# A change to a kernel

A Trainium2 kernel in Tile. Each change is traced through the code before it is run; then its result is given, and at the end why.

## The inputs

From the reference program:

~~~python
kernel_name = 'mk_decoder_postln_d1_seqx_r4_0be323'
~~~

The reference program's inputs, by name, type and shape:

~~~text
x: float32 [16, 256, 256]
ctx_1024: float32 [16, 256, 256]
L0_attn_A: float32 [256]
L0_attn_B: float32 [256, 256]
L0_attn_W: float32 [256, 256]
L0_attn_b: float32 [256]
L0_xattn_Wq: float32 [256, 256]
L0_xattn_bq: float32 [256]
L0_xattn_Wk: float32 [256, 256]
L0_xattn_bk: float32 [256]
L0_xattn_Wv: float32 [256, 256]
L0_xattn_bv: float32 [256]
L0_xattn_Wo: float32 [256, 256]
L0_xattn_bo: float32 [256]
L0_ffn_router_w1: float32 [256, 128]
L0_ffn_router_w2: float32 [128, 16]
L0_ffn_w1: float32 [16, 256, 512]
L0_ffn_w2: float32 [16, 256, 512]
L0_ffn_w3: float32 [16, 512, 256]
~~~

## The kernel

This version passes the check below. Parts that the changes do not touch are left out, as marked.

~~~python
from contextlib import ExitStack
import concourse.bass as bass
import concourse.tile as tile
from concourse import mybir
from concourse.masks import make_identity
from concourse._compat import with_exitstack
F32 = mybir.dt.float32
F32R = mybir.dt.float32r
I32 = mybir.dt.int32
U32 = mybir.dt.uint32
AF = mybir.ActivationFunctionType
ALU = mybir.AluOpType
AX = mybir.AxisListType
PSUM = bass.MemoryType.PSUM
DRAM = bass.MemoryType.DRAM
P = 128
B, S, D = 16, 256, 256
H, DK = 16, 16
WINDOW = 50
E, DFF, RH = 16, 512, 128
CAP = 64
HALF = P // E
PAIRS = B // 2
EPS = 1e-5
# ... lines 25 to 34 stand in the diff
    while live:
        for g in list(live):
            try:
                next(g)
            except StopIteration:
                live.remove(g)
def chain(*gens):
    for g in gens:
        yield from g
@with_exitstack
def decoder_layer(ctx: ExitStack, tc: tile.TileContext, a: dict, out: bass.AP):
    nc = tc.nc
    const = ctx.enter_context(tc.tile_pool(name="const", bufs=1))
    small = ctx.enter_context(tc.tile_pool(name="small", bufs=4))
    dram = ctx.enter_context(tc.tile_pool(name="dram", bufs=1, space=DRAM))
    keep = ctx.enter_context(tc.tile_pool(name="keep", bufs=1))
    ps_m = ctx.enter_context(tc.tile_pool(name="ps_m", bufs=2, space=PSUM))
# ... lines 52 to 57 stand in the diff
    ident = const.tile([P, P], F32, name="ident")
    make_identity(nc, ident)
    identr = const.tile([P, P], F32R, name="identr")
    dve.tensor_copy(identr, ident)
    neghalf = const.tile([P, 4], F32, name="neghalf")
    pool.memset(neghalf, -0.5)
    mask = const.tile([P, 164], F32, name="mask")
    pool.memset(mask, 0.0)
    for half in range(2):
        rows = mask[64 * half : 64 * half + 64]
        for sign in (1, -1):
            pool.affine_select(
                out=rows, in_=rows, pattern=[[sign, 164]], compare_op=ALU.is_ge,
# ... lines 71 to 76 stand in the diff
    idx_g = const.tile([P, E, PAIRS], I32, name="idx_g")
    wgt = const.tile([P, E, PAIRS], F32, name="wgt")
    x2d = [dram.tile([2 * S, D], F32, name=f"x2d_{j}") for j in range(PAIRS)]
    accd = [dram.tile([2 * S, D], F32, name=f"accd_{j}") for j in range(PAIRS)]
    def layernorm(dst, y, n, name, last=False):
        st = small.tile([P, n, 6], F32, tag="st", name=f"st_{name}")
        mv = small.tile([P, n, 2], F32, tag="mv", name=f"mv_{name}")
        for c in range(n):
            dve.bn_stats(st[:, c, :], y[:, c, :])
            dve.bn_aggr(mv[:, c, :], st[:, c, :])
        ve = small.tile([P, n], F32, tag="ve", name=f"ve_{name}")
        pool.tensor_scalar(ve, mv[:, :, 1], EPS, None, ALU.add)
        rstd = small.tile([P, n], F32, tag="rstd", name=f"rstd_{name}")
        pool.tensor_tensor(rstd, ve, neghalf[:, :n], ALU.pow)
        if last:
            shift = small.tile([P, n], F32, tag="shift", name=f"shift_{name}")
            dve.scalar_tensor_tensor(shift, mv[:, :, 0], -1.0, rstd, ALU.mult, ALU.mult)
        for c in range(n):
            if last:
                act.activation(
                    dst[:, c, :], y[:, c, :], AF.Identity, bias=shift[:, c : c + 1],
                    scale=rstd[:, c : c + 1],
                )
            else:
                dve.tensor_scalar(
                    dst[:, c, :], y[:, c, :], mv[:, c, 0:1], rstd[:, c : c + 1],
# ... lines 103 to 127 stand in the diff
        rope = wf.tile([P, 2, 2, DK], F32, name="rope")
        WoT = wa.tile([P, 2, 2, D], F32R, name="WoT")
# ... lines 130 to 140 stand in the diff
            if b >= B:
                return
            xt, xT, ct = (
                io.tile([P, 2, D], F32, tag=n, name=f"{n}_{b}") for n in ("xt", "xT", "ct")
            )
            nc.sync.dma_start(xT, a["xT"][b].rearrange("(k p) s -> p k s", p=P))
            nc.sync.dma_start(xt, a["x"][b].rearrange("(c p) d -> p c d", p=P))
            nc.sync.dma_start(ct, a["ctxT"][b].rearrange("(k p) s -> p k s", p=P))
            loaded[b] = (xt, xT, ct)
        def heads(t):
            b, i = divmod(t, 8)
            ps = ps_h.tile([P, 2, S], F32R, tag="h", name=f"qk_{b}_{i}")
            for c in range(2):
                for n, src in enumerate((kS[b % 2], qS[b % 2])):
                    nc.tensor.transpose(
                        ps[:, n, c * P : (c + 1) * P],
                        src[:, c, 2 * i : 2 * i + 2].rearrange("p h t d -> p (h t d)"), identr,
# ... lines 158 to 274 stand in the diff
                for c in range(2):
                    nc.tensor.transpose(
# ... lines 277 to 282 stand in the diff
            for c in range(2):
                dve.bn_stats(st[:, c, :], y[:, c, :])
                dve.bn_aggr(mv[:, c, :], st[:, c, :])
            return mv
        def deviation(mv, name):
            ve = small.tile([P, 2], F32, tag="ve", name=f"ve_{name}")
            pool.tensor_scalar(ve, mv[:, :, 1], EPS, None, ALU.add)
            rstd = small.tile([P, 2], F32, tag="rstd", name=f"rstd_{name}")
            pool.tensor_tensor(rstd, ve, neghalf[:, :2], ALU.pow)
            return rstd
        def centred(dst, y, mv, rstd):
            for c in range(2):
                dve.tensor_scalar(
# ... lines 296 to 302 stand in the diff
            hf = DK // 2
            nv, t1v, t2v = (t.rearrange("p c (h d) -> p c h d", d=DK) for t in (n, t1, t2))
            cos = rope[:, :, 0, :].unsqueeze(2).to_broadcast([P, 2, H, DK])
            sin = rope[:, :, 1, :].unsqueeze(2).to_broadcast([P, 2, H, DK])
            eng.tensor_tensor(t1v, nv, cos, ALU.mult)
            yield
# ... lines 309 to 468 stand in the diff
            else:
# ... lines 470 to 476 stand in the diff
            idx = keep.tile([P, CAP], U32, tag="idx", name=f"idx_{half}")
            cur = lg
            for r in range(CAP // 8):
                at = slice(8 * r, 8 * r + 8)
                dve.max(out=top[:, at], in_=cur)
                dve.max_index(out=idx[:, at], in_max=top[:, at], in_values=cur)
                if r < CAP // 8 - 1:
                    rest = keep.tile([P, S], F32, tag="rest", name=f"rest_{half}_{r}", bufs=2)
                    dve.match_replace(
                        out=rest, in_to_replace=top[:, at], in_values=cur, imm_value=LOWEST
                    )
                    cur = rest
                step += 1
                yield step, LATE
            nm = small.tile([P, 1], F32, tag="rm", name=f"rm_{half}")
            dve.tensor_scalar(nm, top[:, 0:1], -1.0, None, ALU.mult)
            ex = keep.tile([P, S], F32, tag="rest", name=f"ex_{half}", bufs=2)
            total = small.tile([P, 1], F32, tag="rt", name=f"rt_{half}")
            act.activation(ex, lg, AF.Exp, bias=nm, accum_out=total)
            pt = keep.tile([P, CAP], F32, tag="pt", name=f"pt_{half}")
            act.activation(pt, top, AF.Exp, bias=nm)
            yield step + 1, LATE
            rt = small.tile([P, 1], F32, tag="rr", name=f"rr_{half}")
            dve.reciprocal(rt, total)
            dve.tensor_scalar(pt, pt, rt, None, ALU.mult)
            sm = small.tile([P, 1], F32, tag="rs", name=f"rs_{half}")
            dve.tensor_reduce(sm, pt, AX.X, ALU.add)
            dve.tensor_scalar(sm, sm, 1e-9, None, ALU.add)
            rs = small.tile([P, 1], F32, tag="ri", name=f"ri_{half}")
            dve.reciprocal(rs, sm)
            yield step + 2, LATE
            twice = keep.tile([P, 2, 2, CAP], F32, tag="twice", name=f"twice_{half}")
            for i in range(2):
                dve.tensor_copy(twice[:, 0, i, :], idx)
                dve.tensor_scalar(twice[:, 1, i, :], pt, rs, None, ALU.mult)
            js = slice(half * HALF // 2, (half + 1) * HALF // 2)
            for n, dst in ((0, idx_g), (1, wgt)):
                yield step + 3 + 2 * n, TENSOR
                ps = ps_m.tile([P, HALF // 2, 2, E], F32, tag="m", name=f"pi_{half}_{n}")
                nc.tensor.transpose(
                    ps.rearrange("p j i e -> p (j i e)"),
                    twice[:, n].rearrange("p i c -> p (i c)"), ident,
                )
                yield step + 4 + 2 * n, FIRST
                for i in range(2):
                    rows = slice(CAP * i, CAP * i + CAP)
                    dve.tensor_scalar(
                        dst[rows, :, js].rearrange("p e j -> p j e"), ps[rows, :, i, :],
                        second[rows] if n == 0 else 0.0, None, ALU.add,
# ... lines 526 to 591 stand in the diff
                self.gen, self.start = gen, start
                self.at = next(gen)
            def go(self, step, slot):
                while self.at == (step - self.start, slot):
                    now, self.at = self.at, next(self.gen, None)
                    if self.at is None:
# ... lines 598 to 604 stand in the diff
        for b in range(B):
            sides += [Side(front(b), start[b]), Side(front_context(b), start[b])]
            sides.append(Side(back(b), 8 * b))
            if b % HALF == HALF - 1 and b < B - 1:
                sides.append(Side(route(b // HALF), 8 * b))
        def slot(step, n):
# ... lines 611 to 633 stand in the diff
    gat = ctx.enter_context(tc.tile_pool(name="gat", bufs=4))
    wpools = [ctx.enter_context(tc.tile_pool(name=f"experts{i}", bufs=1)) for i in range(3)]
    big = ctx.enter_context(tc.tile_pool(name="big", bufs=2))
    mid = ctx.enter_context(tc.tile_pool(name="mid", bufs=3))
    ps_g = ctx.enter_context(tc.tile_pool(name="ps_g", bufs=2, space=PSUM))
    ps_x = ctx.enter_context(tc.tile_pool(name="ps_x", bufs=2, space=PSUM))
    raw_of, matrices, gathered = {}, {}, {}
    def load_expert(e):
        if e >= E:
            return
        r1 = raws.tile([P, 2, DFF], F32, tag="r1", name=f"r1_{e}")
        r2 = raws.tile([P, 2, DFF], F32, tag="r2", name=f"r2_{e}")
        r3 = raws.tile([P, 4, D], F32, tag="r3", name=f"r3_{e}")
# ... lines 647 to 650 left out
    def split_expert(e):
        if e >= E:
            return
        ws = []
        for i, r in enumerate(raw_of.pop(e)):
            w = wpools[e % 3].tile([P, 2] + list(r.shape[1:]), F32R, tag=f"w{i}", name=f"w{i}_{e}")
            ws.append(w)
            for k in range(2):
                n = r.shape[1] // 2
                at = slice(k * n, (k + 1) * n)
                split(w[:, 0, at], w[:, 1, at], r[:, at], act, dve)
                yield
        matrices[e] = ws
        load_expert(e + 2)
    def gather(e, j0, nj):
        xT = big.tile([P, 2, 2, nj * P], F32R, tag="xT", name=f"xT_{e}_{j0}")
        for h in range(nj // 2):
            ps = ps_x.tile([P, 2, 2 * P], F32, tag="x", name=f"ptr_{e}_{j0}_{h}")
            for n in range(2):
                j = j0 + 2 * h + n
                xg = gat.tile([P, D], F32, tag="xg", name=f"xg_{e}_{j}")
                pool.indirect_dma_start(
                    out=xg, out_offset=None, in_=x2d[j][:, :],
                    in_offset=bass.IndirectOffsetOnAxis(ap=idx_g[:, e, j : j + 1], axis=0),
                )
                for k in range(2):
                    nc.tensor.transpose(
                        ps[:, k, n * P : (n + 1) * P], xg[:, k * P : (k + 1) * P], ident
                    )
            at = slice(2 * h * P, 2 * (h + 1) * P)
            split(xT[:, 0, :, at], xT[:, 1, :, at], ps)
            yield
        gathered[e, j0] = xT
    def outputs(e, j0, nj, w3, hT):
        for h in range(nj // 2):
            py = ps_m.tile([P, 2, D], F32, tag="m", name=f"py_{e}_{j0}_{h}")
            for n in range(2):
                at = (2 * h + n) * P
                i = 0
                for f in range(4):
                    for l, r in PASSES:
                        nc.tensor.matmul(
                            py[:, n, :], hT[:, l, f, at : at + P], w3[:, r, f, :],
# ... lines 694 to 696 left out
            for n in range(2):
                j = j0 + 2 * h + n
                y = mid.tile([P, D], F32, tag="y", name=f"y_{e}_{j}", bufs=4)
                act.activation(y, py[:, n, :], AF.Copy, scale=wgt[:, e, j : j + 1])
                pool.indirect_dma_start(
                    out=accd[j][:, :],
                    out_offset=bass.IndirectOffsetOnAxis(ap=idx_g[:, e, j : j + 1], axis=0),
                    in_=y, in_offset=None, compute_op=ALU.add,
# ... lines 705 to 708 left out
    waiting = []
    def hidden(e, j0, nj):
        xT = gathered.pop((e, j0))
        w1, w2, w3 = matrices[e]
        cols = nj * P
        hT = big.tile([P, 2, 4, cols], F32R, tag="hT", name=f"eh_{e}_{j0}")
        for f in range(4):
            pair = []
            for w, tag in ((w1, "g"), (w2, "u")):
                ps = ps_g.tile([P, cols], F32, tag=tag, name=f"p{tag}_{e}_{j0}_{f}")
                i = 0
                for k in range(2):
                    for l, r in PASSES:
                        nc.tensor.matmul(
                            ps, w[:, l, k, f * P : (f + 1) * P], xT[:, r, k, :],
# ... lines 724 to 733 left out
            if f == 1 and waiting:
                yield from waiting.pop()
        waiting.append(outputs(e, j0, nj, w3, hT))
# ... lines 737 to 768 left out
def kernel(**inputs):
# ... lines 770 to 772 left out
    def plain(name):
        return np.ascontiguousarray(inputs[name])
    def turned(name):
# ... lines 776 to 811 left out
~~~

## The check

Each version is built for the chip and then run in the instruction-level simulator with its race detector on. The run must end, and the outputs must be finite and agree with the reference within bounds. A version can fail by a data race, a semaphore race, a deadlock, NaN or inf, wrong values, a read of memory that it has not written, or a refusal by the build. The simulator fills memory that was never written with NaN and refuses most reads of bytes that still belong to an earlier tile. Tile gives a tile its slot at its first write; tiles of one tag take their slots in the order in which the code first writes them, while other ready work may be reordered; a deadlock over slots is found when the kernel is built.

## Change 1, to the kernel above

~~~diff
--- before.py
+++ after.py
@@ -25,10 +25,8 @@
 MASKED = -float(2 ** 30)
 LOWEST = -3.0e38
 HIGHEST = 3.0e38
-AHEAD = 3
+LAG = 6
 KEYS = ((0, 114), (14, 178), (78, 242), (142, 256))
-PCOL = (0, 128 + 14, 384 + 78, 640 + 14)
-PAD = 768
 PASSES = ((0, 0), (0, 1), (1, 0))
 def run(*gens):
     live = list(gens)
@@ -52,6 +50,8 @@
     act, dve, pool = nc.scalar, nc.vector, nc.gpsimd
     def copy(eng, dst, src):
         (eng.copy if eng is act else eng.tensor_copy)(dst, src)
+    def remainder(dst, src):
+        dve.tensor_tensor(dst[:, 1], src, dst[:, 0].bitcast(F32), ALU.subtract)
     def split(hi, lo, src, hi_eng=act, lo_eng=dve):
         copy(hi_eng, hi, src)
         lo_eng.tensor_tensor(lo, src, hi.bitcast(F32), ALU.subtract)
@@ -71,6 +71,7 @@
                 fill=MASKED, base=WINDOW - sign * 50, channel_multiplier=-sign,
             )
     masks = (mask[:, 50:164], mask[:, 0:164], mask[:, 0:164], mask[:, 0:114])
+    maskT = const.tile([P, 2, 192], F32R, name="maskT")
     second = const.tile([P, 1], F32, name="second")
     pool.memset(second[:CAP], 0.0)
     pool.memset(second[CAP:], float(S))
@@ -103,25 +104,24 @@
                     ALU.subtract, ALU.mult,
                 )
     with ExitStack() as actx:
-        io = actx.enter_context(tc.tile_pool(name="io", bufs=2))
-        scr = actx.enter_context(tc.tile_pool(name="scr", bufs=2))
+        io = actx.enter_context(tc.tile_pool(name="io", bufs=1))
+        scr = actx.enter_context(tc.tile_pool(name="scr", bufs=1))
         wf = actx.enter_context(tc.tile_pool(name="wf", bufs=1))
         wa = actx.enter_context(tc.tile_pool(name="wa", bufs=1))
         ring = actx.enter_context(tc.tile_pool(name="ring", bufs=2))
-        ps_s = actx.enter_context(tc.tile_pool(name="ps_s", bufs=2, space=PSUM))
-        ps_t = actx.enter_context(tc.tile_pool(name="ps_t", bufs=2, space=PSUM))
         ps_h = actx.enter_context(tc.tile_pool(name="ps_h", bufs=1, space=PSUM))
-        ps_o = actx.enter_context(tc.tile_pool(name="ps_o", bufs=1, space=PSUM))
+        ps_s = actx.enter_context(tc.tile_pool(name="ps_s", bufs=1, space=PSUM))
+        ps_x = actx.enter_context(tc.tile_pool(name="ps_x", bufs=2, space=PSUM))
+        ps_o = actx.enter_context(tc.tile_pool(name="ps_o", bufs=2, space=PSUM))
         def tiles(where, shape, dt, n, name):
             return [where.tile(shape, dt, name=f"{name}{i}") for i in range(n)]
-        def zero(t):
-            pool.memset(t.bitcast(F32) if t.dtype == F32R else t, 0.0)
+        def fill(t, eng=pool, value=0.0):
+            eng.memset(t.bitcast(F32) if t.dtype == F32R else t, value)
         def both(t):
             return t.to_broadcast([P, 2, D])
-        BT, WT, WkT, WvT = (
-            wf.tile([P, 2, D], F32, name=f"w_{n}") for n in ("BT", "WT", "WkT", "WvT")
+        BT, WT, WkT, WvT, WqT = (
+            wf.tile([P, 2, 2, D], F32R, name=f"w_{n}") for n in ("BT", "WT", "WkT", "WvT", "WqT")
         )
-        WqT = wf.tile([P, 2, 2, D], F32R, name="w_WqT")
         b_s5, bk, bq, bo = (wf.tile([P, 1, D], F32, name=n) for n in ("b_s5", "bk", "bq", "bo"))
         ab = wf.tile([P, 2], F32, name="ab")
         abc = wf.tile([P, 2, S], F32, name="abc")
@@ -130,11 +130,22 @@
         rw1 = keep.tile([P, 2, 2, RH], F32R, name="rw1")
         rw2 = keep.tile([P, 2 * P - E], F32, name="rw2")
         v_ring = tiles(wa, [P, 2, H, 2 * DK], F32, 3, "v")
-        q_ring = tiles(wa, [P, 4, 2, 64], F32R, AHEAD + 2, "qb")
-        p_ring = tiles(wa, [P, PAD], F32, 3, "p")
+        ones = wa.tile([P, 2, 2 * DK], F32, name="ones")
+        k_ring = tiles(wa, [P, 4, S], F32R, 3, "kh")
+        q_ring = tiles(wa, [P, 4, 4, 2, 64], F32R, 3, "qh")
         qS, kS = (tiles(wa, [P, 2, H, 4, DK], F32R, 2, n) for n in ("qS", "kS"))
-        loaded, ready, placed, attended, logits = {}, {}, {}, {}, {}
-        turned, score_ps, prob_ps, probs, sums = {}, {}, {}, {}, {}
+        plain = scr.tile([P, 2, 192], F32, tag="kn", name="plain_mask")
+        pool.memset(plain, 0.0)
+        for c in range(2):
+            for sign in (1, -1):
+                pool.affine_select(
+                    out=plain[:, c], in_=plain[:, c], pattern=[[sign, 192]],
+                    compare_op=ALU.is_ge, fill=MASKED, base=WINDOW - sign * 64 * c,
+                    channel_multiplier=-sign,
+                )
+        dve.tensor_copy(maskT, plain)
+        loaded, ready, attended, logits = {}, {}, {}, {}
+        turned, row_ps, maxima_of, col_ps, probs, po_of = {}, {}, {}, {}, {}, {}
         def rows_of(name):
             return a[name].rearrange("(k p) n -> p k n", p=P)
         def load(b):
@@ -158,117 +169,115 @@
                     )
             turned[t] = ps
         def heads_out(t):
+            n, j = divmod(t, 4)
+            ps = turned.pop(t)
+            act.copy(k_ring[n % 3][:, j], ps[:, 0])
+            for h in range(2):
+                rows = slice(64 * h, 64 * h + 64)
+                act.copy(
+                    q_ring[n % 3][rows, j, :, h, :],
+                    ps[rows, 1].rearrange("p (w q) -> p w q", w=4),
+                )
+        def scores(t, s):
             b, i = divmod(t, 8)
-            ps = turned.pop(t)
-            kq = ring.tile([P, 2, S], F32R, tag="kq", name=f"kq_{b}_{i}", bufs=AHEAD + 2)
-            copy(dve if i % 4 == 3 else act, kq, ps)
-            qT = q_ring[t % len(q_ring)]
-            for hd in range(2):
-                rows = slice(64 * hd, 64 * hd + 64)
-                nc.sync.dma_start(
-                    qT[rows, :, hd, :].bitcast(F32),
-                    kq[rows, 1].bitcast(F32).rearrange("p (w q) -> p w q", w=4),
-                )
-            placed[t] = (qT, kq)
-        def scores(t):
+            n, j = divmod(t, 4)
+            sc = ps_s.tile([P, 2, 164], F32, tag="s", name=f"sc_{b}_{i}_{s}")
+            for w in (2 * s, 2 * s + 1):
+                k0, k1 = KEYS[w]
+                row_ps[t, w] = sc[:, w % 2, : k1 - k0]
+                nc.tensor.matmul(
+                    row_ps[t, w], q_ring[n % 3][:, j, w].rearrange("p h q -> p (h q)"),
+                    k_ring[n % 3][:, j, k0:k1], start=True, stop=True,
+                )
+        def maxima(t, s):
+            n, j = divmod(t, 4)
+            if n not in maxima_of:
+                maxima_of[n] = ring.tile([P, 4, 4], F32, tag="nm", name=f"nm_{n}")
+            for w in (2 * s, 2 * s + 1):
+                n_k = KEYS[w][1] - KEYS[w][0]
+                sn = ring.tile([P, 164], F32, tag="sn", name=f"sn_{t}_{w}", bufs=1)
+                dve.tensor_tensor_reduce(
+                    out=sn[:, :n_k], in0=row_ps.pop((t, w)), in1=masks[w], scale=-1.0,
+                    scalar=HIGHEST, op0=ALU.add, op1=ALU.min,
+                    accum_out=maxima_of[n][:, j, w : w + 1],
+                )
+        def maxima_rows(t):
+            n, j = divmod(t, 4)
+            if j < 3:
+                return
+            ps = ps_h.tile([16, P], F32, tag="h", name=f"nmT_{n}")
+            nc.tensor.transpose(ps, maxima_of.pop(n).rearrange("p j w -> p (j w)"), ident)
+            nr = ring.tile([16, 2, P], F32R, tag="nr", name=f"nr_{n}")
+            split(nr[:, 0], nr[:, 1], ps)
+            for h in range(2):
+                for part in range(2):
+                    at = 64 * h + 48 + part
+                    nc.sync.dma_start(
+                        q_ring[n % 3][at : at + 1, :, :, h, :].bitcast(F32),
+                        nr[:, part, 64 * h : 64 * h + 64].bitcast(F32),
+                    )
+        def columns(t, c):
             b, i = divmod(t, 8)
-            qT, kq = placed.pop(t)
-            for s in range(2):
-                sc = ps_s.tile([P, 2, 164], F32, tag="s", name=f"sc_{b}_{i}_{s}")
-                for j in range(2):
-                    w = 2 * s + j
-                    k0, k1 = KEYS[w]
-                    nc.tensor.matmul(
-                        sc[:, j, : k1 - k0], qT[:, w].rearrange("p h q -> p (h q)"),
-                        kq[:, 0, k0:k1], start=True, stop=True,
-                    )
-                    score_ps[t, w] = sc[:, j, : k1 - k0]
-        def exponents(t):
+            n, j = divmod(t, 4)
+            ps = ps_x.tile([P, 2, 192], F32, tag="x", name=f"st_{b}_{i}_{c}")
+            nc.tensor.matmul(
+                ps, identr, maskT[:, c : c + 1].to_broadcast([P, 2, 192]),
+                start=True, stop=False, skip_group_check=True,
+            )
+            for h in range(2):
+                rows = slice(64 * h, 64 * h + 64)
+                nc.tensor.matmul(
+                    ps[:, h], k_ring[n % 3][rows, j, c * P : (c + 1) * P],
+                    q_ring[n % 3][rows, j, c : c + 3, h, :], start=False, stop=True,
+                    skip_group_check=True,
+                )
+            col_ps[t, c] = ps
+        def exponents(t, c):
             b, i = divmod(t, 8)
-            sn = ring.tile([P, 4, 164], F32, tag="sn", name=f"sn_{b}_{i}")
-            nm = small.tile([P, 4], F32, tag="nm", name=f"nm_{b}_{i}")
-            sm = small.tile([P, 4], F32, tag="sm", name=f"sm_{b}_{i}")
-            p = p_ring[t % len(p_ring)]
-            for w in range(4):
-                n = KEYS[w][1] - KEYS[w][0]
-                dve.tensor_tensor_reduce(
-                    out=sn[:, w, :n], in0=score_ps.pop((t, w)), in1=masks[w],
-                    scale=-(DK ** -0.5), scalar=HIGHEST, op0=ALU.add, op1=ALU.min,
-                    accum_out=nm[:, w : w + 1],
-                )
-                act.activation(
-                    p[:, PCOL[w] : PCOL[w] + n], sn[:, w, :n], AF.Exp,
-                    bias=nm[:, w : w + 1], scale=-1.0, accum_out=sm[:, w : w + 1],
-                )
-            probs[t] = (p, sm)
-        def normalised(t):
-            b, i = divmod(t, 8)
-            p, sm = probs[t]
-            rc = small.tile([P, 4], F32, tag="rc", name=f"rc_{b}_{i}")
-            dve.reciprocal(rc, sm)
-            for ws, n in ((slice(1, 3), 164), (slice(0, 4, 3), 114)):
-                at, step = PCOL[ws.start], (PCOL[2] - PCOL[1], PCOL[3] - PCOL[0])[n == 114]
-                pv = bass.AP(
-                    p.tensor, p.offset + at, [list(p.ap[0]), [step, 2], [1, n]]
-                )
-                pool.tensor_tensor(
-                    pv, pv, rc[:, ws].unsqueeze(2).to_broadcast([P, 2, n]), ALU.mult
-                )
-        def transpose(t):
-            b, i = divmod(t, 8)
-            p, _ = probs.pop(t)
-            prob_ps[t] = []
-            for c, blocks in ((0, (0, 1, 3)), (1, (2, 4, 5))):
-                ps = ps_t.tile([P, 3, 2, 64], F32, tag="t", name=f"pp_{b}_{i}_{c}")
-                for n, blk in enumerate(blocks):
-                    nc.tensor.transpose(
-                        ps[:, n].rearrange("p h q -> p (h q)"), p[:, blk * P : (blk + 1) * P],
-                        ident,
-                    )
-                prob_ps[t].append(ps)
-        def transpose_out(t):
-            b, i = divmod(t, 8)
-            pT = ring.tile([P, 2, 3, 2, 64], F32, tag="pT", name=f"pT_{b}_{i}", bufs=3)
-            for c, ps in enumerate(prob_ps.pop(t)):
-                copy((act, dve)[c], pT[:, c], ps)
-            probs[t, "T"] = pT
-        def values(t):
+            if c == 0:
+                probs[t] = ring.tile([P, 2, 2, 192], F32, tag="pT", name=f"pT_{b}_{i}", bufs=3)
+            act.activation(probs[t][:, c], col_ps.pop((t, c)), AF.Exp, scale=DK ** -0.5)
+        def weighed(t, c, n):
             b, i = divmod(t, 8)
             g, j = divmod(i, 4)
-            pT = probs.pop((t, "T"))
-            v = v_ring[b % 3]
-            if j == 0:
-                sums[b, g] = ps_o.tile([P, S], F32, tag="o", name=f"po_{b}_{g}")
-            po = sums[b, g]
-            for c in range(2):
-                for hd in range(2):
-                    at = 64 * hd + 32 * (j // 2)
-                    nc.tensor.matmul(
-                        po[at : at + 32, 64 * c : 64 * c + 192], v[:, c, 2 * i + hd, :],
-                        pT[:, c, :, hd, :], start=(j % 2 == 0 and c == 0),
-                        stop=(j % 2 == 1 and c == 1), skip_group_check=True,
-                    )
+            if (b, g) not in po_of:
+                po_of[b, g] = ps_o.tile([P, 2, S], F32, tag="o", name=f"po_{b}_{g}")
+            for h in range(2):
+                at = 64 * h + 32 * (j % 2)
+                w = ones[:, j // 2] if n else v_ring[b % 3][:, c, 2 * i + h, :]
+                nc.tensor.matmul(
+                    po_of[b, g][at : at + 32, n, 64 * c : 64 * c + 192], w,
+                    probs[t][:, c, h, :], start=(j < 2 and c == 0 and n == 0),
+                    stop=(j >= 2 and c == 1), skip_group_check=True,
+                )
         def values_out(t):
             b, i = divmod(t, 8)
-            if i % 4 == 3:
-                oT = ring.tile([P, 2, S], F32R, tag="oT", name=f"oT_{b}_{i // 4}")
-                split(oT[:, 0], oT[:, 1], sums.pop((b, i // 4)))
-                attended.setdefault(b, []).append(oT)
-        def project(lhsT, w, name):
-            ps = ps_m.tile([P, 2, D], F32, tag="m", name=f"ps_{name}")
-            for c in range(2):
-                for k in range(2):
-                    nc.tensor.matmul(
-                        ps[:, c, :], lhsT[:, k, c * P : (c + 1) * P], w[:, k, :],
-                        start=(k == 0), stop=(k == 1),
-                    )
-            return ps
-        def project3(ps, lhsTs, ws):
+            g, j = divmod(i, 4)
+            if j < 3:
+                return
+            po = po_of.pop((b, g))
+            rc = ring.tile([P, S], F32, tag="rc", name=f"rc_{b}_{g}", bufs=1)
+            dve.reciprocal(rc, po[:, 1])
+            o = ring.tile([P, S], F32, tag="o", name=f"o_{b}_{g}", bufs=1)
+            dve.tensor_tensor(o, po[:, 0], rc, ALU.mult)
+            oT = ring.tile([P, 2, S], F32R, tag="oT", name=f"oT_{b}_{g}", bufs=3)
+            split(oT[:, 0], oT[:, 1], o, act, pool)
+            attended.setdefault(b, []).append(oT)
+        def project(ps, lhsTs, ws):
             n, last = 0, len(lhsTs) * len(PASSES) - 1
             for lhsT, w in zip(lhsTs, ws, strict=True):
                 for l, r in PASSES:
                     nc.tensor.matmul(ps, lhsT(l), w(r), start=(n == 0), stop=(n == last))
                     n += 1
+        def projected(src, w, name):
+            ps = ps_m.tile([P, 2, D], F32, tag="m", name=f"ps_{name}")
+            for c in range(2):
+                project(
+                    ps[:, c, :],
+                    [lambda l, k=k: src[:, l, k, c * P : (c + 1) * P] for k in range(2)],
+                    [lambda r, k=k: w[:, r, k, :] for k in range(2)],
+                )
+            return ps
         def transposed(src, name):
             ps = ps_m.tile([P, 2, S], F32, tag="m", name=f"ps_{name}")
             for k in range(2):
@@ -277,6 +286,10 @@
                         ps[:, k, c * P : (c + 1) * P], src[:, c, k * P : (k + 1) * P], ident
                     )
             return ps
+        def parts(src, tag, b, bufs=1):
+            t = scr.tile([P, 2, 2, S], F32R, tag=tag, name=f"{tag}_{b}", bufs=bufs)
+            split(t[:, 0], t[:, 1], src, act, dve if b < 1 else pool)
+            return t
         def statistics(y, name):
             st = small.tile([P, 2, 6], F32, tag="st", name=f"st_{name}")
             mv = small.tile([P, 2, 2], F32, tag="mv", name=f"mv_{name}")
@@ -296,7 +309,7 @@
                     dst[:, c, :], y[:, c, :], mv[:, c, 0:1], rstd[:, c : c + 1],
                     ALU.subtract, ALU.mult,
                 )
-        def rotation(n, r, eng, name):
+        def rotation(n, eng, name):
             t1, t2 = (
                 scr.tile([P, 2, D], F32, tag="t", name=f"t{i}_{name}", bufs=4) for i in (1, 2)
             )
@@ -309,160 +322,156 @@
             eng.tensor_tensor(t2v[:, :, :, :hf], nv[:, :, :, hf:], sin[:, :, :, :hf], ALU.mult)
             eng.tensor_tensor(t2v[:, :, :, hf:], nv[:, :, :, :hf], sin[:, :, :, hf:], ALU.mult)
             yield
-            eng.tensor_tensor(r, t1, t2, ALU.add)
-            yield
-        def parts_of(dst, src, high, rest):
-            sv = src.rearrange("p c (h d) -> p c h d", d=DK)
+            eng.tensor_tensor(t1, t1, t2, ALU.add)
+            yield t1v
+        def score_parts(dst, sv, high, rest, eng):
             for c in range(2):
                 act.copy(dst[:, c, :, high, :], sv[:, c].unsqueeze(2).to_broadcast([P, H, 2, DK]))
             yield
-            (dve if rest == 2 else pool).tensor_tensor(
+            eng.tensor_tensor(
                 dst[:, :, :, rest, :], sv, dst[:, :, :, 0, :].bitcast(F32), ALU.subtract
             )
             yield
         def front(b):
+            eng = dve if b < 1 else pool
             yield -3, LATE
             if b > 0:
                 load(b)
-            yield 0, TENSOR
+            yield 0, LATE
             xt, xT, ct = loaded[b]
+            xr = parts(xT, "xr", b)
+            yield 2, TENSOR
             pu = ps_m.tile([P, 2, S], F32, tag="m", name=f"pu_{b}")
             for n in range(2):
-                for k in range(2):
-                    nc.tensor.matmul(
-                        pu[:, n, :], BT[:, k, n * P : (n + 1) * P], xT[:, k, :],
-                        start=(k == 0), stop=(k == 1),
-                    )
-            yield 0, LATE
+                project(
+                    pu[:, n, :],
+                    [lambda l, k=k: BT[:, l, k, n * P : (n + 1) * P] for k in range(2)],
+                    [lambda r, k=k: xr[:, r, k, :] for k in range(2)],
+                )
+            yield 3, LATE
             xb = scr.tile([P, 2, D], F32, tag="xb", name=f"xb_{b}")
             pool.tensor_tensor(xb, xt, both(b_s5), ALU.add)
-            yield 1, FIRST
             hT = scr.tile([P, 2, S], F32, tag="hT", name=f"hT_{b}")
             for n in range(2):
                 dve.tensor_tensor_scan(
                     hT[:, n, :], abc[:, n, :], pu[:, n, :], 0.0, ALU.mult, ALU.add
                 )
-            yield 2, TENSOR
-            py = project(hT, WT, f"y_{b}")
-            yield 3, FIRST
-            x1 = scr.tile([P, 2, D], F32, tag="y", name=f"y_{b}")
+            yield 4, LATE
+            hr = parts(hT, "hr", b)
+            yield 6, TENSOR
+            py = projected(hr, WT, f"y_{b}")
+            yield 7, FIRST
+            x1 = scr.tile([P, 2, D], F32, tag="y", name=f"y_{b}", bufs=2)
             dve.tensor_tensor(x1, py, xb, ALU.add)
-            yield 3, LATE
+            yield 7, LATE
             mv = statistics(x1, f"a{b}")
-            yield 4, LATE
+            yield 8, LATE
             rstd = deviation(mv, f"a{b}")
-            yield 5, LATE
+            yield 9, LATE
             centred(x1, x1, mv, rstd)
-            yield 6, TENSOR
+            yield 10, TENSOR
             ps = transposed(x1, f"x1T_{b}")
-            yield 6, LATE
-            x1b = ring.tile([P, 2, D], F32, tag="x1b", name=f"x1b_{b}", bufs=4)
+            yield 11, FIRST
+            x1T = scr.tile([P, 2, 2, S], F32R, tag="x1T", name=f"x1T_{b}")
+            act.copy(x1T[:, 0], ps)
+            yield 11, LATE
+            remainder(x1T, ps)
+            yield 13, TENSOR
+            pq = projected(x1T, WqT, f"q_{b}")
+            yield 14, FIRST
+            qn = scr.tile([P, 2, D], F32, tag="qn", name=f"qn_{b}")
+            dve.tensor_tensor(qn, pq, both(bq), ALU.add)
+            yield 15, LATE
+            rot = rotation(qn, eng, f"q_{b}")
+            next(rot)
+            yield 16, LATE
+            next(rot)
+            yield 17, LATE
+            qr = next(rot)
+            yield 18, LATE
+            x1b = ring.tile([P, 2, D], F32, tag="x1b", name=f"x1b_{b}", bufs=3)
             pool.tensor_tensor(x1b, x1, both(bo), ALU.add)
             ready[b] = x1b
-            yield 7, FIRST
-            x1T = scr.tile([P, 2, 2, S], F32R, tag="x1T", name=f"x1T_{b}", bufs=1)
-            split(x1T[:, 0], x1T[:, 1], ps)
-            yield 9, TENSOR
-            pq = ps_m.tile([P, 2, D], F32, tag="m", name=f"pq_{b}")
-            for c in range(2):
-                project3(
-                    pq[:, c, :],
-                    [lambda l, k=k: x1T[:, l, k, c * P : (c + 1) * P] for k in range(2)],
-                    [lambda r, k=k: WqT[:, r, k, :] for k in range(2)],
-                )
-            yield 10, FIRST
-            qn = scr.tile([P, 2, D], F32, tag="n", name=f"qn_{b}")
-            dve.tensor_tensor(qn, pq, both(bq), ALU.add)
-            yield 11, LATE
-            qr = scr.tile([P, 2, D], F32, tag="qr", name=f"qr_{b}", bufs=1)
-            rot = rotation(qn, qr, dve if b == 0 else pool, f"q_{b}")
-            next(rot)
-            next(rot)
-            yield 12, LATE
-            next(rot)
-            yield 13, LATE
-            out = parts_of(qS[b % 2], qr, slice(0, 2), 2)
+            out = score_parts(qS[b % 2], qr, slice(0, 2), 2, eng)
             next(out)
-            yield 14, LATE
+            yield 19, LATE
             next(out)
         def front_context(b):
-            yield 3, TENSOR
-            xt, xT, ct = loaded.pop(b)
-            pk = project(ct, WkT, f"k_{b}")
-            yield 4, FIRST
-            kn = scr.tile([P, 2, D], F32, tag="n", name=f"kn_{b}")
+            eng = dve if b < 1 else pool
+            yield 5, LATE
+            cr = parts(loaded.pop(b)[2], "cr", b, 2)
+            yield 7, TENSOR
+            pk = projected(cr, WkT, f"k_{b}")
+            yield 8, FIRST
+            kn = scr.tile([P, 2, D], F32, tag="kn", name=f"kn_{b}")
             dve.tensor_tensor(kn, pk, both(bk), ALU.add)
-            yield 5, TENSOR
-            pv = project(ct, WvT, f"v_{b}")
-            yield 5, LATE
-            kr = scr.tile([P, 2, D], F32, tag="kr", name=f"kr_{b}", bufs=1)
-            rot = rotation(kn, kr, dve if b == 0 else pool, f"k_{b}")
+            yield 13, LATE
+            rot = rotation(kn, eng, f"k_{b}")
             next(rot)
-            yield 6, FIRST
-            v = v_ring[b % 3]
-            for pos in range(2):
-                for c in range(2):
-                    dst = v[:, c].rearrange("p (j s h) d -> p j s h d", s=2, h=2)
-                    src = pv[:, c].rearrange("p (j s h d) -> p j s h d", s=2, h=2, d=DK)
-                    copy(
-                        (act, dve)[pos], dst[:, :, pos, :, pos * DK : pos * DK + DK],
-                        src[:, :, pos],
-                    )
-            yield 6, LATE
+            yield 14, LATE
             next(rot)
-            yield 7, LATE
-            next(rot)
-            yield 8, LATE
-            out = parts_of(kS[b % 2], kr, slice(0, 3, 2), 1)
+            yield 15, LATE
+            kr = next(rot)
+            yield 16, LATE
+            out = score_parts(kS[b % 2], kr, slice(0, 3, 2), 1, eng)
             next(out)
-            yield 9, LATE
+            yield 17, TENSOR
+            pv = projected(cr, WvT, f"v_{b}")
+            yield 17, LATE
             next(out)
+            yield 18, FIRST
+            v = v_ring[b % 3].rearrange("p c (g s r) d -> p (c g) s r d", g=2, s=2)
+            src = pv.rearrange("p c (g s r d) -> p (c g) s r d", g=2, s=2, d=DK)
+            for s in range(2):
+                act.copy(v[:, :, s, :, s * DK : s * DK + DK], src[:, :, s])
         def back(b):
-            yield 12, TENSOR
+            yield 18, TENSOR
             outs, x1b = attended.pop(b), ready.pop(b)
             pz = ps_m.tile([P, 2, D], F32, tag="m", name=f"pz_{b}")
             for c in range(2):
-                project3(
+                project(
                     pz[:, c, :],
                     [lambda l, g=g: outs[g][:, l, c * P : (c + 1) * P] for g in range(2)],
                     [lambda r, g=g: WoT[:, r, g, :] for g in range(2)],
                 )
-            yield 13, FIRST
+            yield 19, FIRST
             x2 = keep.tile([P, 2, D], F32, tag="x2", name=f"x2_{b}", bufs=2)
             dve.tensor_tensor(x2, pz, x1b, ALU.add)
-            yield 13, LATE
+            yield 19, LATE
             mv = statistics(x2, f"b{b}")
-            yield 14, LATE
+            yield 20, LATE
             rstd = deviation(mv, f"b{b}")
-            yield 15, LATE
+            yield 21, LATE
             centred(x2, x2, mv, rstd)
-            yield 16, TENSOR
+            yield 22, TENSOR
             ps = transposed(x2, f"x2T_{b}")
-            yield 16, LATE
+            yield 22, LATE
             rows = slice((b % 2) * S, (b % 2 + 1) * S)
             for dst in (x2d, accd):
                 nc.sync.dma_start(dst[b // 2][rows, :].rearrange("(c p) d -> p c d", p=P), x2)
-            yield 17, FIRST
+            yield 23, FIRST
             x2T = keep.tile([P, 2, 2, S], F32R, tag="x2T", name=f"x2T_{b}")
-            split(x2T[:, 0], x2T[:, 1], ps)
-            yield 18, TENSOR
+            act.copy(x2T[:, 0], ps)
+            yield 23, LATE
+            remainder(x2T, ps)
+            yield 24, TENSOR
             pr = ps_m.tile([P, S], F32, tag="m", name=f"pr_{b}")
-            project3(
+            project(
                 pr, [lambda l, k=k: rw1[:, l, k, :] for k in range(2)],
                 [lambda r, k=k: x2T[:, r, k, :] for k in range(2)],
             )
-            yield 19, FIRST
+            yield 25, FIRST
             th = keep.tile([P, S], F32, tag="th", name=f"th_{b}")
             act.activation(th, pr, AF.Tanh, scale=0.5)
-            yield 19, LATE
+            yield 25, LATE
             rh = keep.tile([P, S], F32, tag="rh", name=f"rh_{b}")
             dve.scalar_tensor_tensor(rh, th, 1.0, pr, ALU.add, ALU.mult)
-            yield 21, TENSOR
+            yield 27, TENSOR
             i = b % HALF
             at = P - E - E * i
             pl = ps_m.tile([P, S], F32, tag="m", name=f"pl_{b}")
             nc.tensor.matmul(pl, rw2[:, at : at + P], rh, start=True, stop=True)
-            yield 22, FIRST
+            yield 28, FIRST
             if i == 0:
                 logits[b // HALF] = keep.tile([P, S], F32, tag="lg", name=f"lg_{b}", bufs=2)
                 dve.tensor_scalar(logits[b // HALF], pl, 0.5, None, ALU.mult)
@@ -470,7 +479,7 @@
                 lg = logits[b // HALF]
                 dve.scalar_tensor_tensor(lg, pl, 0.5, lg, ALU.mult, ALU.add)
         def route(half):
-            step = 23
+            step = 29
             yield step, LATE
             lg = logits.pop(half)
             top = keep.tile([P, CAP], F32, tag="top", name=f"top_{half}")
@@ -526,66 +535,72 @@
                     )
         def prepare():
             yield 0, FIRST
-            xt, xT, ct = (
-                io.tile([P, 2, D], F32, tag=n, name=f"{n}_0") for n in ("xt", "xT", "ct")
-            )
-            nc.sync.dma_start(xT, a["xT"][0].rearrange("(k p) s -> p k s", p=P))
-            nc.scalar.dma_start(BT, rows_of("BT"))
+            def raw(name, queue, like=None):
+                t = scr.tile([P, 2, RH if name == "rw1" else D], F32, tag="t",
+                             name=f"raw_{name}", bufs=4)
+                queue.dma_start(t, rows_of(name))
+                return t
+            load(0)
+            raw_B = raw("BT", nc.scalar)
             nc.scalar.dma_start(ab, a["A"].rearrange("(k p) -> p k", p=P))
-            nc.sync.dma_start(xt, a["x"][0].rearrange("(c p) d -> p c d", p=P))
-            nc.scalar.dma_start(WT, rows_of("WT"))
-            nc.sync.dma_start(b_s5[:, 0, :], a["b"].partition_broadcast(P))
-            nc.sync.dma_start(ct, a["ctxT"][0].rearrange("(k p) s -> p k s", p=P))
-            loaded[0] = (xt, xT, ct)
-            nc.scalar.dma_start(WkT, rows_of("WkT"))
-            load(1)
-            dve.tensor_copy(abc, ab.unsqueeze(2).to_broadcast([P, 2, S]))
+            raw_W = raw("WT", nc.scalar)
+            nc.scalar.dma_start(b_s5[:, 0, :], a["b"].partition_broadcast(P))
+            raw_k = raw("WkT", nc.scalar)
             nc.scalar.dma_start(bk[:, 0, :], a["bk"].partition_broadcast(P))
             nc.scalar.dma_start(rope, a["rope"].rearrange("(c p) t d -> p c t d", p=P))
-            raw_q = scr.tile([P, 2, D], F32, tag="t", name="raw_q", bufs=4)
-            nc.sync.dma_start(raw_q, rows_of("WqT"))
-            nc.scalar.dma_start(WvT, rows_of("WvT"))
+            dve.tensor_copy(abc, ab.unsqueeze(2).to_broadcast([P, 2, S]))
+            split(BT[:, 0], BT[:, 1], raw_B)
+            yield 1, LATE
+            raw_q = raw("WqT", nc.sync)
             nc.scalar.dma_start(bq[:, 0, :], a["bq"].partition_broadcast(P))
+            split(WT[:, 0], WT[:, 1], raw_W)
+            yield 2, LATE
+            raw_v = raw("WvT", nc.sync)
+            split(WkT[:, 0], WkT[:, 1], raw_k)
+            fill(q_ring[0])
+            yield 3, LATE
             nc.scalar.dma_start(bo[:, 0, :], a["bo"].partition_broadcast(P))
             bvT = small.tile([P, 2], F32, tag="bvT", name="bvT", bufs=1)
             nc.scalar.dma_start(bvT, a["bv"].rearrange("(k p) -> p k", p=P))
-            raw_o = scr.tile([P, 2, D], F32, tag="t", name="raw_o", bufs=4)
-            nc.sync.dma_start(raw_o, rows_of("WoT"))
+            raw_o = raw("WoT", nc.sync)
+            split(WqT[:, 0], WqT[:, 1], raw_q)
+            for t in qS:
+                fill(t[:, :, :, 3, :])
+            for t in kS:
+                fill(t[:, :, :, 3, :], value=1.0)
+            yield 4, LATE
             raw_t = scr.tile([P, 2, D], F32, tag="t", name="raw_t", bufs=4)
-            src = a["WoT"].rearrange("(g j hd d) n -> j hd d g n", g=2, j=4, hd=2)
+            src = a["WoT"].rearrange("(g s r hd d) n -> r s hd d g n", g=2, s=2, r=2, hd=2)
             for hd in range(2):
-                for j in range(4):
-                    at = 64 * hd + 16 * j
-                    nc.sync.dma_start(raw_t[at : at + 16], src[j, hd])
-            raw_r = scr.tile([P, 2, RH], F32, tag="t", name="raw_r", bufs=4)
-            nc.sync.dma_start(raw_r, rows_of("rw1"))
-            yield 1, LATE
-            zero(q_ring[0])
-            zero(q_ring[1])
-            yield 2, LATE
-            split(WqT[:, 0], WqT[:, 1], raw_q)
-            for t in qS + kS:
-                zero(t[:, :, :, 3, :])
-            bvb = scr.tile([P, 2, P], F32, tag="n", name="bvb")
+                for r in range(2):
+                    for s in range(2):
+                        at = 64 * hd + 32 * r + 16 * s
+                        nc.sync.dma_start(raw_t[at : at + 16], src[r, s, hd])
+            split(WvT[:, 0], WvT[:, 1], raw_v)
+            fill(q_ring[1])
+            yield 5, LATE
+            raw_r = raw("rw1", nc.sync)
+            bvb = scr.tile([P, 2, P], F32, tag="qn", name="bvb")
             dve.tensor_copy(bvb, bvT.unsqueeze(2).to_broadcast([P, 2, P]))
-            yield 3, TENSOR
+            yield 6, TENSOR
             pb = ps_m.tile([P, D], F32, tag="m", name="pb")
             for k in range(2):
                 nc.tensor.matmul(pb, bvb[:, k, :], raw_o[:, k, :], start=(k == 0), stop=(k == 1))
-            yield 4, FIRST
+            yield 7, FIRST
             dve.tensor_tensor(bo[:, 0, :], pb, bo[:, 0, :], ALU.add)
-            yield 4, LATE
-            for t in v_ring[:2] + p_ring[:1]:
-                zero(t)
-            dve.memset(rw2, 0.0)
+            yield 7, LATE
+            for t in v_ring:
+                fill(t)
+            fill(ones)
+            for s in range(2):
+                fill(ones[:, s, s * DK : s * DK + DK], value=1.0)
+            fill(rw2)
             nc.sync.dma_start(rw2[:, P - E : P], a["rw2"])
-            yield 7, LATE
-            for t in q_ring[2:] + p_ring[1:]:
-                zero(t)
+            fill(q_ring[2])
+            yield 8, LATE
             split(WoT[:, 0], WoT[:, 1], raw_t)
-            yield 8, LATE
+            yield 9, LATE
             split(rw1[:, 0], rw1[:, 1], raw_r)
-            zero(v_ring[2])
         FIRST, TENSOR, LATE = range(3)
         class Side:
             def __init__(self, gen, start):
@@ -598,7 +613,7 @@
                         return False
                     assert self.at > now
                 return True
-        start = [8 * b - 18 for b in range(B)]
+        start = [8 * b - 22 for b in range(B)]
         start[1] = start[0] + 2
         T = start[0] - 3
         sides = [Side(prepare(), start[0])]
@@ -611,23 +626,26 @@
             for s in list(sides):
                 if not s.go(step, n):
                     sides.remove(s)
-        def at(fn, t):
+        def at(fn, t, *args):
             if 0 <= t < 8 * B:
-                fn(t)
+                fn(t, *args)
         with tc.manual_schedule():
             while sides:
                 slot(T, FIRST)
-                at(values_out, T - 4)
-                at(normalised, T - 1)
-                at(transpose, T - 2)
-                at(values, T - 3)
-                slot(T, TENSOR)
-                at(heads_out, T + AHEAD - 1)
-                at(exponents, T)
-                at(transpose_out, T - 2)
+                at(values_out, T - LAG - 3)
+                at(heads_out, T + 2)
+                for c in range(2):
+                    at(scores, T, c)
+                    at(maxima, T, c)
+                    at(weighed, T - LAG - 1, c, 0)
+                    at(weighed, T - LAG - 2, c, 1)
+                    at(columns, T - LAG, c)
+                    at(exponents, T - LAG, c)
+                    if c == 0:
+                        slot(T, TENSOR)
                 slot(T, LATE)
-                at(heads, T + AHEAD)
-                at(scores, T + 1)
+                at(maxima_rows, T - 1)
+                at(heads, T + 3)
                 T += 1
         routing = route(1)
     raws = ctx.enter_context(tc.tile_pool(name="raws", bufs=2))
~~~

### Trace

1. The diff, in order.
 - Constants: `LAG = 6` replaces `AHEAD`; `PCOL` and `PAD` go. New `remainder`; new `maskT` [P,2,192] F32R.
 - Pools: `io` and `scr` drop from `bufs=2` to `bufs=1`. PSUM becomes ps_m 2, ps_h 1, ps_s 1, ps_x 2, ps_o 2.
 - Weights become hi/lo F32R pairs. New `ones`, `k_ring`, `q_ring` (three each).
 - Attention: row scores give only maxima. `maxima_rows` writes them into q rows 48 and 49. `columns` makes transposed scores on a mask matmul; `exponents`, `weighed` and `values_out` follow.
 - `front`, `front_context`, `back`, `route`: new step numbers and single-slot tags xr, hr, x1T, qn, xb, hT.
 - `prepare`: calls `load(0)` and no longer `load(1)`.
 - Driver: `start = [8 * b - 22 ...]`, `start[1] = start[0] + 2`, new order of calls inside `tc.manual_schedule()`.

2. PSUM count. With one tag per pool, 2+1+1+2+2 = 8 banks. Each tile is at most [P,2,256] fp32, 2 KiB. The sum is exactly the eight banks that the Trainium skill gives on its PSUM page, so the space fits.

3. Does the single ps_h slot block? `heads(T+3)` closes step T, and `heads_out` reads that tile near the start of step T+1. `maxima_rows` comes later in T+1 and ends its own tile with `split` before `heads(T+4)`. The two users alternate, so this slot closes.

4. ps_s and ps_x. `scores(T,c)` is followed at once by `maxima(T,c)`, which pops both row views before the next c. `columns` is followed at once by `exponents`. For ps_o, group G is first written at step 4G+7 and last read by `values_out` at 4G+12; group G+1 starts at 4G+11 and G+2 at 4G+15. Two slots suffice.

5. Accumulation bits in `weighed`. For j=0, `start` holds at c=0, n=0 and clears the whole bank on quadrants 0 and 2; j=1 does so on 1 and 3. The n=1 columns come one step later with clear bits and overwrite. c=1 writes columns 64 to 255: 64 to 191 add, 192 to 255 overwrite. j=2 and 3 only add. Every row receives a positive sum, because `ones[:, 0]` covers the first 16 rows of a quadrant and `ones[:, 1]` the other 16. `raw_t` places head 8g+4s+2r+hd at 64hd+32r+16s, which matches. No stale sum appears.

6. The mask and the maxima. For c=1, p=0, x=64: key 128, query 128, so both signs give 50-64+64 = 50 and 50+64-64 = 50, unmasked as expected. K slot 3 is filled with 1.0 and q slot 3 with 0. Row scores ignore slot 3; after `maxima_rows` at step 4n+4, `columns` from 4n+6 adds the hi and lo negative maximum. The slot `q_ring[n % 3]` is rewritten first by `heads_out` at 4n+10, after the last `columns` at 4n+9. The values line up.

7. `columns` on the PE. `k_ring[...][rows, ...]` with `rows` 0-63 and 64-127 gives two 64-row tiles, and both outputs, `ps[:, 0]` and `ps[:, 1]`, lie in one bank on the same quadrants. The Trainium skill on PSUM says that TensorE writes from different row tiles of one tiling mode into one bank × quadrant at the same time collide. The two h matmuls stand next to each other with no wait between them. This is an open hazard, possible at run time from the first `columns` on.

8. Now the loads. Both `load(1)` and `load(0)` write tags xt, xT, ct of `io`, now one slot each. The question is which comes first. `front(b)` opens with `yield -3, LATE`, then `if b > 0: load(b)`. `Side.go` runs a part when `self.at == (step - self.start, slot)`. For b=1, start[1] = -22+2 = -20, so `load(1)` runs at T = -23, LATE. The loop begins at T = -25, so that slot is visited. `prepare` has start -22 and `yield 0, FIRST`, so `load(0)` runs at T = -22, one step later. `load` prints no guard beyond `if b >= B: return`.

9. Why the removed lines did not meet this. Formerly `io` had two slots. Starts were -18 and -16: `load(1)` at -19, tiles for 0 at -18, then a second `load(1)` in `prepare`, which replaced `loaded[1]`. The first copies of batch 1 had no reader, so their slot came free. Now the only copy of batch 1 stands in the only slot, with readers to come.

10. Following the slot. xT_1 takes the xT slot at T=-23. Its reader is `xr = parts(xT, "xr", b)` for b=1, at step 0 of start -20, T=-20. xT_0 cannot be written before that reader has finished. The reader of xT_0 is `parts(xT, "xr", 0)` at T=-22, whose `split` begins with `act.copy`. ScalarE's queue is strict FIFO by the Trainium skill, so batch 1's `act.copy` at T=-20 stands behind batch 0's. The tag xr also has one slot, first written by xr_0, whose readers are the `BT` matmuls at T=-20. So xr_0 waits for xT_0, xT_0 for the release of xT_1, and xT_1 for xr_1, which stands behind xr_0.

11. Can reordering undo the circle? `tc.manual_schedule()` surrounds these calls, and tiles of one tag are first written in code order in any case: xT_1 before xT_0, xr_0 before xr_1. Both orders are fixed by the code. xt (read by `xb` at step 3) and ct (read by `cr` at step 5) have the same crossing. No printed line breaks it.

12. Remaining places. From b=2 on, start is 8b-22, so `load(2)` is at T=-9. Batch 1's ct is read at T=-15 and its xt at T=-17, so later loads follow their predecessors' readers. Only the opening pair is inverted. The `maxima_rows` DMA pairs [1,4,4,64] with [16,64], 1024 elements each in the same order; whether the builder takes unequal shapes is not printed.

13. Weighing. The row-tile collision of step 7 needs a running kernel. The crossing of batch 1 and batch 0 on the single `io` slots is certain on every order, and slot deadlocks are found at the build. The forecast is a deadlock over the xt/xT/ct slots, before any simulation.

Verdict before the run: it deadlocks (chance of passing: 7 in 100).

### Result

The version deadlocked.

~~~text
DeadlockException: Deadlock detected!
Tile xT_0_194 (needed by I-196, InstDMACopy from kernel.py::157) is waiting for a slot of tag 'xT' of pool 'io' (bufs=1); all of that tag's slots are held by xT_1_188.
If the tiles on a line above must be live at the same time, raise bufs= for their tag or give some of them another tag.
  line 826, in kernel: with tile.TileContext(nc, schedule_with_timeline_sim=True) as tc:
~~~

## Trying a fix

Steps 8 to 10 found it: xT_0_194, needed by I-196, waits on xT_1_188, because `start[1] = start[0] + 2` puts `load(1)` first. Spacing 8 orders all three tags and tag `t`, unlike a larger `io`. Likewise `route(0)` asks `ps_m` for a third tile at T=96; steps 42 and 46 have room.

~~~diff
--- before.py
+++ after.py
@@ -521,5 +521,5 @@
             js = slice(half * HALF // 2, (half + 1) * HALF // 2)
             for n, dst in ((0, idx_g), (1, wgt)):
-                yield step + 3 + 2 * n, TENSOR
+                yield step + 5 + 4 * n, TENSOR
                 ps = ps_m.tile([P, HALF // 2, 2, E], F32, tag="m", name=f"pi_{half}_{n}")
                 nc.tensor.transpose(
@@ -527,5 +527,5 @@
                     twice[:, n].rearrange("p i c -> p (i c)"), ident,
                 )
-                yield step + 4 + 2 * n, FIRST
+                yield step + 6 + 4 * n, FIRST
                 for i in range(2):
                     rows = slice(CAP * i, CAP * i + CAP)
@@ -615,5 +615,4 @@
                 return True
         start = [8 * b - 22 for b in range(B)]
-        start[1] = start[0] + 2
         T = start[0] - 3
         sides = [Side(prepare(), start[0])]
~~~

With start -14, `load(1)` runs at T=-17 LATE, behind the `cr` read of batch 0 in the same slot, and `qS` of batch 1 is still complete at T=5, just before `heads(8)`. The routing tiles now meet one other `ps_m` tile each, at T=98 and T=102. The space total is unchanged. Left open are the row-tile matmuls of step 7 and slot orders in left-out lines, which the deadlock could have hidden. Chance of passing: 72 in 100.

The patched version failed with a data race.

~~~text
PsumBankConflict: PSUM bank conflict (core 0): PE WRITE(st_0_0_0_804) and the earlier PE WRITE(st_0_0_0_804) both use PSUM bank 4, partitions 0-31, and nothing orders them: the earlier instruction is PE instruction #247 and engine PE is only synchronized with PE instructions through #239. PSUM collision: two Tensor Engine matmuls from different row tiles (stationary operands at SBUF partitions 0 and 64, tiling mode 64x128) write the same PSUM bank quadrant (partitions 0-127 and 0-127) without ordering. The PE array runs different row tiles of one tiling mode concurrently; on trn2 this is NRT error 1004 (PSUM_COLLISION) at 4 or more fp32 columns per matmul and silently wrong sums at 1-2 columns. Order the two with a semaphore wait, or put them on different banks. (neuron-cc's scheduler fences such pairs, in a pass concourse does not run; Tile serializes the accesses to each PSUM bank.)
[cut]
~~~

### A second try, on top of the first

The first fault is gone: the build passes, and the hazard of step 7 now shows. The message names tile st_0_0_0_804, bank 4, and stationary operands at partitions 0 and 64 in mode 64x128. These are the two matmuls per `h` in `columns`, which the change wrote with `rows` on `k_ring` and `q_ring`. A repair has to put both into one row tile or into two banks; all 8 banks are taken. `fill` zeroes each `q_ring` tile, and `heads_out` and the `maxima_rows` DMAs write slot `h` only on partitions 64h to 64h+63. The other 64 rows of that slot stay zero, so contracting over all 128 partitions adds nothing and gives the same sums. The mask matmul before them already spans 128 rows, and `weighed` splits columns of the array only. Dropping `rows` is enough.

~~~diff
--- before.py
+++ after.py
@@ -226,8 +226,7 @@
             )
             for h in range(2):
-                rows = slice(64 * h, 64 * h + 64)
                 nc.tensor.matmul(
-                    ps[:, h], k_ring[n % 3][rows, j, c * P : (c + 1) * P],
-                    q_ring[n % 3][rows, j, c : c + 3, h, :], start=False, stop=True,
+                    ps[:, h], k_ring[n % 3][:, j, c * P : (c + 1) * P],
+                    q_ring[n % 3][:, j, c : c + 3, h, :], start=False, stop=True,
                     skip_group_check=True,
                 )
~~~

All three matmuls into a `ps_x` tile now use partitions 0 to 127, so no pair of row tiles remains and queue order suffices. The added products are finite keys times zeros written before the first `heads_out`. No tile or bank is added. The remaining risk is what the early stop at instruction #247 hid: the bits in `weighed`, the bounds on the values, and the cut rest of the message. Chance of passing: 80 in 100.

The patched version passed the check.

The pass confirms both mends; no chip ran it. It cures both faults, giving up batch 1's early start and the 64-row tiles. The `route` hunk was not tested alone, and no message named `ps_m`. "The two matmuls per `h`" are one matmul for each `h`. "A repair has to" is too strong: a semaphore wait also serves, and the two `ps_x` slots are already two banks. "The early stop at instruction #247" misreads the message: #247 is the earlier write.

## Why change 1 failed

The rule given with the check decides the first fault: tiles of one tag are first written in code order, so here, where batch 0's readers stand first in their queues, each one-slot `io` tag must be written and read by batch 0 before batch 1 takes it. Two `io` slots covered the inverted order before the change.

The second fault is decided by the rule that the Trainium skill gives on its PSUM page: different row tiles of one tiling mode may not write one bank and quadrant at the same time. Tile gives two TensorE writes that follow each other in a bank of one tile queue order only, which does not keep row tiles apart. Before the change `scores` contracted over all 128 partitions, and no matmul pair like that in `columns` stood in the removed lines.

On a chip. The build stops while the instructions are being ordered, so no program exists and nothing reaches a chip.

The trace in hindsight. The forecast of a deadlock over the `io` slots was right. Steps 8 and 10 decided it and hold: `load(1)` at -23, `load(0)` at -22, and the circle through `xr`. The `xr` link is read from the code; the message names only the `xT` pair, and the same crossing for `xt` and `ct` was not run.

Step 7's open hazard was real and was reported once the deadlock was gone.

Step 1 is loose: `ones` is one tile, not three, and `q_ring` was reshaped, not new. Step 12's "Only the opening pair is inverted" holds for the `io` loads only: by the code, `kn_1` asks for the single `kn` slot at T=-12, before `kn_0` is read at -9 and -8. The patched version moves `kn_1` to -6. Step 12's doubt over the `maxima_rows` shapes is answered for the build and the simulator, because the patched version keeps that DMA.

To carry over. When a pool shared by successive batches is cut to one slot, list the steps at which each batch first writes and last reads each tag, prologue and shifted starts included. Check that the reads of the tile that holds the slot do not wait, through another tile or a queue, for the tile that takes the slot next. An open hazard beside a build fault still needs its own mend, because the build fault hides it.
